# A change to a kernel

A Trainium2 kernel in raw Bass. Each change is traced through the code before it is run; then its result is given, and at the end why.

## The inputs

From the reference program:

~~~python
kernel_name = 'mk_flamingo_gated_d1_seqx_r4_95759a'
_drawn_inputs = setup_inputs
def setup_inputs(seed: int=0):
    np.random.seed(seed)
    _w = jnp.asarray
    def _rec_inputs():
        import jax
        import jax.numpy as jnp
        _rk = jax.random.key(seed)
        x = 7.22e-05 + 1 * jax.random.normal(jax.random.fold_in(_rk, 1), (16, 128, 512), jnp.float32)
        _lenS = 128 - jax.random.randint(jax.random.fold_in(_rk, 7), (16,), 0, max(1, 128 // 4) + 1, jnp.int32)
        _lenS2 = 128 - jax.random.randint(jax.random.fold_in(_rk, 8), (16,), 0, max(1, 128 // 4) + 1, jnp.int32)
        _ctx_2048P = jax.random.normal(jax.random.fold_in(_rk, 11), (16, 16, 512), jnp.float32)
        _ctx_2048c = jax.random.dirichlet(jax.random.fold_in(_rk, 511), 0.3 * jnp.ones((16,), jnp.float32), (16, 128))
        _ctx_2048t = jnp.einsum('bsk,bkd->bsd', _ctx_2048c, _ctx_2048P)
        _ctx_2048t = _ctx_2048t * jax.lax.rsqrt(jnp.mean(jnp.square(_ctx_2048t)) + 1e-12) * 0.953939
        ctx_2048 = 4.13588e-05 + 0.999923 * (_ctx_2048t + 0.3 * jax.random.normal(jax.random.fold_in(_rk, 611), (16, 128, 512), jnp.float32))
        _g = jax.random.normal(jax.random.fold_in(_rk, 9001), (2, 1), jnp.float32)
        _g = jnp.sign(_g) * jnp.maximum(jnp.abs(_g), 1.0) + (_g == 0) * 1.0
        g_xattn = _g[0]
        g_ffn = _g[1]
        return (x, ctx_2048, g_xattn, g_ffn)
    x, ctx_2048, g_xattn, g_ffn = _rec_inputs()
    def _L0_xattn_setup():
        import jax, jax.numpy as jnp
        import numpy as np
        N_HEAD = 8
        key = jax.random.key(seed)
        k1, k2, k3 = jax.random.split(key, 3)
        b, d, m = (4, 256, 512)
        c, n = (256, 512)
        q = jax.random.normal(k1, (b, d, m), dtype=jnp.float32)
        k = jax.random.normal(k2, (d // d * b, d, n), dtype=jnp.float32).reshape(b, d, n)
        v = jax.random.normal(k3, (b, c, n), dtype=jnp.float32)
        return {'q': q, 'k': k, 'v': v}
    _L0_xattn_all = _L0_xattn_setup()
    _L0_xattn_in = {k: v for k, v in _L0_xattn_all.items() if k in ()}
    del _L0_xattn_all
    def _L0_ffn_setup():
        import jax, jax.numpy as jnp
        import numpy as np
        B, S, H, E = (4, 512, 512, 8)
        key = jax.random.key(seed)
        k_x, k_wg, k_w, k_b = jax.random.split(key, 4)
        x = jax.random.normal(k_x, (B, S, H), dtype=jnp.float32)
        wg = jax.random.normal(k_wg, (H, E), dtype=jnp.float32) * (1.0 / np.sqrt(H))
        W = jax.random.normal(k_w, (E, H, H), dtype=jnp.float32) * (1.0 / np.sqrt(H))
        b = jax.random.normal(k_b, (E, H), dtype=jnp.float32) * 0.01
        return {'x': x, 'wg': wg, 'W': W, 'b': b}
    _L0_ffn_all = _L0_ffn_setup()
    _L0_ffn_in = {k: v for k, v in _L0_ffn_all.items() if k in ('wg', 'W', 'b')}
    del _L0_ffn_all
    return {'x': x, 'ctx_2048': ctx_2048, 'g_xattn': g_xattn, 'g_ffn': g_ffn, 'L0_ffn_wg': _L0_ffn_in['wg'], 'L0_ffn_W': _L0_ffn_in['W'], 'L0_ffn_b': _L0_ffn_in['b']}
def setup_inputs(seed=0):
    import zlib
    import numpy as np
    out = dict(_drawn_inputs(seed))
    spreads = {}
    factors = {'L0_ffn_b': 8.0}
    for name, (base, spread) in spreads.items():
        noise = np.random.default_rng([zlib.crc32(name.encode()), seed]).standard_normal(out[name].shape)
        drawn = base * np.exp(spread * noise) if base else spread * noise
        out[name] = jnp.asarray(drawn.astype(out[name].dtype))
    for name, factor in factors.items():
        out[name] = (out[name] * factor).astype(out[name].dtype)
    return out
~~~

## The kernel

This version passes the check below. Parts that the changes do not touch are left out, as marked.

~~~python
import concourse.bass as bass
from concourse import mybir
from contextlib import ExitStack
F32, BF16, I32, U32 = mybir.dt.float32, mybir.dt.bfloat16, mybir.dt.int32, mybir.dt.uint32
ALU = mybir.AluOpType
ACT = mybir.ActivationFunctionType
AX = mybir.AxisListType
NB, ROWS, DM = 16, 128, 512
NH, DH = 8, 16
NG, NJ = 2, 4
NC = DM // 128
STEPS = NG * NC
NP = 3
TERMS = 6
KS = TERMS * DH
KA = 128
EPS = 1e-5
NE = 8
NT = NB * ROWS
CAP = NT
TILE, ENTRY = 128, 32
NSLOT = NT // TILE + NE - 1
GROUPS = ((0, 8), (8, 12), (12, 14), (14, 16))
ROUTED = (9, 13, 15, None)
EARLY = -(-(14 * ROWS - (TILE - 1) * NE) // TILE)
PHASES = ((2, 0, EARLY), (3, EARLY, NSLOT - EARLY))
NONE = 2 * NT
REC = 2 * DM
NREC = 4
MAGIC = 1.5 * 2.0 ** 23
RING_FIRST, RING_BATCH = 33, 34
DVE_BATCH, POOL_BATCH = 2, 15
def phase_of(s):
    return next(n for n, (_, first, slots) in enumerate(PHASES) if first <= s < first + slots)
class Batch:
    def __init__(self, i, p):
        self.i, self.p = i + p // 2, p % 2
        self.b = self.i * 2 + self.p
    def known(self, b):
        return isinstance(self.b, int) and self.b == b
    def plus(self, n):
        return Batch(self.i, self.p + n) if n >= 0 else Batch(self.i - 1, self.p + n + 2)
class Chain:
    def __init__(self, eng, sem):
        self.eng, self.sem, self.base, self.n = eng, sem, 0, 0
    def add(self, op):
        op.then_inc(self.sem, 1)
        self.n += 1
    def settle(self):
        self.eng.wait_ge(self.sem, self.base + self.n)
def wait(eng, sem, value):
    if not isinstance(value, int) or value > 0:
        eng.wait_ge(sem, value)
def stand_alone(eng):
    eng.nop(nofuse=True)
class Turns:
    def __init__(self, base):
        self.base = base
        self.odd = base if isinstance(base, int) else RING_FIRST
    def at(self, n):
        return self.base + n
    def slot(self, n):
        return (self.odd + n) % 2
    def free(self, n):
        return self.base + (n - 1)
def ring_of(B):
    return Turns(B.b * RING_BATCH + RING_FIRST)
def build(nc, x_rows, x_perm, k_perm, v_t, w_t, wg_t, bias, g_attn, g_ffn, out):
    ctx = ExitStack()
    with ctx:
        def sb(name, shape, dt=F32):
            return ctx.enter_context(nc.sbuf_tensor(name, shape, dt))
        def sem(name):
            return ctx.enter_context(nc.semaphore(name))
        parts_dram = nc.dram_tensor("parts_dram", [NB, 2, NP, ROWS, DM], BF16, kind="Internal").ap()
        recs_dram = nc.dram_tensor("recs_dram", [NT, REC], F32, kind="Internal").ap()
        table_dram = nc.dram_tensor("table_dram", [NE * CAP, 2], I32, kind="Internal").ap()
# ... lines 78 to 163 left out
        ps_scores = ctx.enter_context(nc.psum_tensor("ps_scores", [128, 2, 2, DM], F32))
        ps_ring = ctx.enter_context(nc.psum_tensor("ps_ring", [128, 2, DM], F32))
        ps_pv = ctx.enter_context(nc.psum_tensor("ps_pv", [128, NG, DM], F32))
        ps_y = ps_scores[:, 0]
        ps_xt = ps_scores[:, 1]
        consts_in = sem("consts_in")
        table_set = sem("table_set")
# ... lines 171 to 199 left out
        onehot_ready, dest_ready, gate_ready = sem("onehot_ready"), sem("dest_ready"), sem("gate_ready")
# ... lines 201 to 203 left out
        tokens_in, cols_ready = sem("tokens_in"), sem("cols_ready")
        rec_in = [sem(f"rec_in{r}") for r in range(NREC)]
        f_xt_full, f_xt_ready = sem("f_xt_full"), sem("f_xt_ready")
        y_full, y_ready = sem("y_full"), sem("y_ready")
        y_stored = [sem(f"y_stored{r}") for r in range(NREC)]
        STACK_CONSTS, VALUE_CONSTS = 2, 3
        DVE_CONSTS = 20
        BIAS_CLEAR = VALUE_CONSTS + 7
        POOL_CONSTS = 14
# ... lines 213 to 215 left out
        def rounds(eng, emit, after_first=None):
            for n in range(2):
                emit(Batch(n // 2, n % 2), n > 0, False, True, True)
            start = after_first() if after_first else None
            with eng.Fori(1, 4) as i:
                for p in range(2):
                    B = Batch(i, p)
                    if start is not None:
                        start[0].base, start[0].n = (i - 1) * (2 * start[2]) + (start[1] + p * start[2]), 0
                    emit(B, True, True, True, True)
                    if start is not None:
                        assert start[0].n == start[2], (start[0].n, start[2])
            if start is not None:
                start[0].base, start[0].n = start[1] + 6 * start[2], 0
            for n in range(8, NB):
                emit(Batch(n // 2, n % 2), True, True, n + 1 < NB, n + 3 < NB)
# ... lines 232 to 245 left out
            def load_residual(B):
                wait(sp, x1_done, B.b)
                if not isinstance(B.b, int):
                    stand_alone(sp)
                sp.dma_start(x_in[:], x_rows[bass.ds(B.b, 1)].rearrange("o p m -> (o p) m")).then_inc(x_loaded, 16)
# ... lines 251 to 265 left out
            def load_weights(B):
                n = NC * NE * DM // NB
                for piece in range(2):
                    sp.dma_start(w_sb[:].rearrange("p c e n -> p (c e n)")[:, bass.ds(B.b * (2 * n) + piece * n, n)],
                                 w_t[bass.ds(B.b * 2 + piece, 1)].rearrange("o p n -> (o p) n")).then_inc(w_loaded, 16)
            def store_record(B):
                sp.wait_ge(xn2_ready, B.b + 1)
                stand_alone(sp)
                sp.dma_start(recs_dram[bass.ds(B.b * ROWS, ROWS)], rec[:, B.p]).then_inc(rec_out[B.p], 16)
# ... lines 275 to 313 left out
        def _(pool):
# ... lines 315 to 350 left out
            def rstd1(B):
                wait(pool, qn_ready, B.b)
                rstd(B, ln1_stats, mv1, rs1, ln1_rstd, float(DH))
            def rstd2(B):
                wait(pool, xn2_ready, B.b)
                rstd(B, ln2_stats, mv2, rs2, ln2_rstd, 1.0)
            def copy_values(B):
                pool.wait_ge(v_loaded, B.b * 16 + 16)
                wait(pool, pv_done, (B.b - 1) * STEPS)
                stand_alone(pool)
                chain.add(nc.gpsimd.tensor_copy(v_ones[:, B.p, :, 0, :, 0:DH], v_in[:, :, 0]))
                nc.gpsimd.tensor_copy(v_ones[:, B.p, :, 1, :, DH:2 * DH], v_in[:, :, 1]).then_inc(v_ready, 1)
            def rests(B):
                for n, (s, src) in enumerate(((1, k_in), (0, qn))):
                    pool.wait_ge(high_cast, B.b * 2 + (n + 1))
                    wait(pool, low_ready, B.b * 2)
                    nc.gpsimd.tensor_tensor(resid[:, s], src[:], parts[:, s, 0], ALU.subtract).then_inc(rest_ready, 1)
# ... lines 368 to 374 left out
            def add_attention(B):
                pool.wait_ge(high_read, B.b + 1)
                chain.add(nc.gpsimd.tensor_tensor(num[:], low_num[:], high_num[:], ALU.add))
                chain.settle()
                pool.wait_ge(recip_ready, B.b + 1)
                pool.wait_ge(x_loaded, B.b * 16 + 16)
                wait(pool, rec_out[B.p], B.i * 16)
                if not isinstance(B.b, int):
                    stand_alone(pool)
                chain.add(nc.gpsimd.tensor_tensor(num[:], num[:], den[:], ALU.mult))
                chain.settle()
                nc.gpsimd.tensor_tensor(rec[:, B.p, DM:2 * DM], num[:], x_in[:], ALU.add).then_inc(x1_done, 1)
            def split_maxima(B, g):
                if g == 1:
                    pool.wait_ge(ring_free, ring_of(B).at(1 if B.known(NB - 1) else 2))
                else:
                    pool.wait_ge(ring_free, start_turns.at(18) if B.known(0) else ring_of(B.plus(-1)).at(19))
                stand_alone(pool)
                chain.add(nc.gpsimd.tensor_copy(shift_parts[:, g, 0], shift[:, g]))
                chain.settle()
                chain.add(nc.gpsimd.tensor_tensor(shift_rest[:, g], shift[:, g], shift_parts[:, g, 0], ALU.subtract))
                chain.settle()
                if not isinstance(B.b, int):
                    stand_alone(pool)
                chain.add(nc.gpsimd.tensor_copy(shift_parts[:, g, 1], shift_rest[:, g]))
                chain.settle()
                nc.gpsimd.tensor_tensor(shift_parts[:, g, 2], shift_rest[:, g], shift_parts[:, g, 1],
                                        ALU.subtract).then_inc(shift_ready, 1)
            def load_shift(B, g):
                pool.wait_ge(shift_ready, B.b * 2 + (g + 1))
                stand_alone(pool)
                for t in range(NP):
                    pool.dma_start(q_stack[KS + t:KS + t + 1, B.p, g].rearrange("o j (c m) -> o (j c) m", c=NC),
                                 shift_parts[:, g, t]).then_inc(shift_in[g], 16)
            def store_tokens(first, last):
                for b in range(first, last):
                    pool.indirect_dma_start(table_dram, bass.IndirectOffsetOnAxis(ap=dest_i[:, b:b + 1], axis=0),
                                            entries[:, b], None).then_inc(table_out, 16)
            def spread_sums(B, g):
                pool.wait_ge(inverted, B.b * 2 + (g + 1))
                if g == 0:
                    wait(pool, recip_ready, B.b)
                stand_alone(pool)
                to = 0 if g == 0 else DH
                nc.gpsimd.tensor_copy(recip_turned[:].rearrange("p (t c) -> p t c", c=32)[:, :, to:to + DH],
                                      recip[:, g].unsqueeze(2).to_broadcast([128, DM // 32, DH])).then_inc(spread, 1)
            def read_slots(phase):
                pool.wait_ge(slots_ready, phase + 1)
                pool.wait_ge(table_out, 16 * GROUPS[PHASES[phase][0]][1])
                if phase > 0:
                    pool.wait_ge(cols_ready, phase)
                    chain.add(nc.gpsimd.iota(slot_tokens[:].rearrange("p q o -> p (q o)"), [[0, 64]], base=NONE,
                                             channel_multiplier=0))
                    chain.settle()
                pool.indirect_dma_start(slot_tokens[:].rearrange("p q o -> p (q o)"), None, table_blocks,
                                        bass.IndirectOffsetOnAxis(ap=slot_block[:, 0:1], axis=0),
                                        bounds_check=NE * CAP // ENTRY - 1, oob_is_err=False).then_inc(tokens_in, 16)
            def split_bias():
                pool.wait_ge(bias_in, 16 * 3)
                chain.add(nc.gpsimd.tensor_copy(bias_parts[:], bias_rows[:]))
                chain.settle()
                chain.add(nc.gpsimd.tensor_tensor(bias_rows[:], bias_rows[:], bias_parts[:], ALU.subtract))
                chain.settle()
                chain.add(nc.gpsimd.tensor_copy(bias_mid[:], bias_rows[:]))
                chain.settle()
                chain.add(nc.gpsimd.tensor_copy(bias_parts[32:64], bias_mid[32:64]))
                chain.settle()
                nc.gpsimd.tensor_tensor(bias_parts[64:128], bias_rows[64:128], bias_mid[64:128],
                                        ALU.subtract).then_inc(bias_split, 1)
                pool.wait_ge(bias_split, 1)
            def records_stored(batches):
                for p in range(2):
                    pool.wait_ge(rec_out[p], 16 * batches // 2)
            def gather(s):
                phase, r = phase_of(s), s % NREC
                wait(pool, y_ready, s - (NREC - 1))
                group, first, _ = PHASES[phase]
                stored, col = GROUPS[group][1] * ROWS, s - first
                pool.indirect_dma_start(recs_in[r], None, recs_dram[0:stored],
                                        bass.IndirectOffsetOnAxis(ap=token_cols[:, phase, col:col + 1], axis=0),
                                        bounds_check=stored - 1, oob_is_err=False).then_inc(rec_in[r], 16)
            def scatter(s):
                phase, r = phase_of(s), s % NREC
                col = s - PHASES[phase][1]
                pool.wait_ge(y_ready, s + 1)
                pool.indirect_dma_start(out, bass.IndirectOffsetOnAxis(ap=token_cols[:, phase, col:col + 1], axis=0),
                                        y_out[r], None,
                                        bounds_check=NT - 1, oob_is_err=False).then_inc(y_stored[r], 16)
            for n in range(3):
                B = Batch(n // 2, n % 2)
# ... lines 465 to 467 left out
                if n == 0:
                    pool.wait_ge(dve_const, VALUE_CONSTS)
                    copy_values(B)
            split_maxima(Batch(0, 0), 0)
            load_shift(Batch(0, 0), 0)
            def emit(B, prev, prev2, nxt, prep):
                if prep:
                    rstd1(B.plus(3))
                split_maxima(B, 1)
                load_shift(B, 1)
                if prev:
                    spread_sums(B.plus(-1), 1)
                    add_attention(B.plus(-1))
                if prep:
                    rests(B.plus(3))
                if prev:
                    rstd2(B.plus(-1))
                if B.known(ROUTED[0]):
                    pool.wait_ge(table_set, 16)
                    pool.wait_ge(dest_ready, 1)
                    store_tokens(0, 4)
                if B.known(ROUTED[1]):
                    pool.wait_ge(dest_ready, 2)
                    store_tokens(*GROUPS[1])
                if B.known(ROUTED[2]):
                    pool.wait_ge(dest_ready, 3)
                    store_tokens(*GROUPS[2])
                    read_slots(0)
                    records_stored(GROUPS[2][1])
                    pool.wait_ge(cols_ready, 1)
                    for s in range(NREC):
                        gather(s)
                if nxt:
                    split_maxima(B.plus(1), 0)
                    load_shift(B.plus(1), 0)
                if prep:
                    lows(B.plus(3))
                if nxt:
                    copy_values(B.plus(1))
                spread_sums(B, 0)
                if B.known(ROUTED[0]):
                    store_tokens(4, 8)
                if B.known(1):
                    split_bias()
            rounds(pool, emit, lambda: (chain, chain.n, POOL_BATCH))
            last = Batch(7, 1)
            spread_sums(last, 1)
            rstd2(last)
            for s in range(NSLOT):
                if s == 3:
                    pool.wait_ge(dest_ready, 4)
                    store_tokens(*GROUPS[3])
                    read_slots(1)
                if s + NREC == EARLY:
                    pool.wait_ge(cols_ready, 2)
                    records_stored(NB)
                scatter(s)
                if s + NREC < NSLOT:
                    gather(s + NREC)
            for r in range(NREC):
                pool.wait_ge(y_stored[r], 16 * len(range(r, NSLOT, NREC)))
        @block.scalar
        def _(act):
            act.wait_ge(consts_in, 16 * 3)
            nc.scalar.activation(gates[:, 2:4], gates[:, 0:2], ACT.Tanh).then_inc(gates_ready, 1)
            def norm1(B):
                act.wait_ge(ln1_rstd, B.b + 1)
                wait(act, rest_ready, B.b * 2)
                nc.scalar.activation(qn[:], xp_in[:], ACT.Identity, bias=rs1[:, 2:3], scale=rs1[:, 1:2]).then_inc(qn_ready, 1)
            def norm2(B):
                act.wait_ge(ln2_rstd, B.b + 1)
                nc.scalar.activation(rec[:, B.p, 0:DM], rec[:, B.p, DM:2 * DM], ACT.Identity, bias=rs2[:, 2:3],
                                     scale=rs2[:, 1:2]).then_inc(xn2_ready, 1)
            def take_rows(B):
                act.wait_ge(rows_full, B.b + 1)
                nc.scalar.copy(xt[:].rearrange("p c n -> p (c n)"), rows_bank).then_inc(rows_taken, 1)
            def cast_high(B, s):
                src, ready, value = ((qn, qn_ready, B.b + 1), (k_in, xk_in, B.b * 32 + 32))[s]
                act.wait_ge(ready, value)
                wait(act, parts_out, B.b * 16)
                nc.scalar.copy(parts[:, s, 0], src[:]).then_inc(high_cast, 1)
            def cast_mid(B):
                for n, s in enumerate((1, 0)):
                    act.wait_ge(rest_ready, B.b * 2 + (n + 1))
                    nc.scalar.copy(parts[:, s, 1], resid[:, s]).then_inc(mid_cast, 1)
            def read_low(B):
                act.wait_ge(pv_done, B.b * STEPS + NC)
                wait(act, x1_done, B.b)
                nc.scalar.mul(low_num[:], ps_pv[:, 0], low_gate[:]).then_inc(low_read, 1)
            def read_high(B):
                act.wait_ge(high_turned, B.b + 1)
                nc.scalar.mul(high_num[:], ps_pv[:, 1], high_gate[:]).then_inc(high_read, 1)
            def exp_gates(group):
                first, end = GROUPS[group]
                act.wait_ge(top_ready, group + 1)
                nc.scalar.activation(gate_exp[:, first:end], below_top[:, first:end], ACT.Exp).then_inc(gate_summed, 1)
            def evacuate(s, bank):
                act.wait_ge(f_xt_full, s + 1)
                wait(act, y_full, s - 1)
                nc.scalar.copy(f_xt[:, s % 2].rearrange("p c n -> p (c n)"), bank).then_inc(f_xt_ready, 1)
            def exps(B, k):
                for jp in range(2):
                    act.wait_ge(scores_ready, B.b * (2 * STEPS) + (2 * k + jp + 1))
                    if jp == 0:
                        wait(act, pv_done, B.b * STEPS + (k - 1))
                    nc.scalar.activation(probs[:, k % 2, 2 * jp:2 * jp + 2], ps_scores[:, jp], ACT.Exp).then_inc(exp_done, 1)
            for n in range(3):
                B = Batch(n // 2, n % 2)
# ... lines 576 to 594 left out
                            exp_gates(group)
                    if k == (5 if B.known(NB - 1) else 4) and prev:
                        norm2(B.plus(-1))
                    if k == 5:
                        read_low(B)
                    if k == 7 and prev:
                        take_rows(B.plus(-1))
            rounds(act, emit)
            read_high(Batch(7, 1))
            for s in range(NSLOT):
                if s == 3:
                    norm2(Batch(7, 1))
                    take_rows(Batch(7, 1))
                if s == 4:
                    exp_gates(3)
                evacuate(s, ps_xt[:, s % 2])
        @block.vector
        def _(dve):
            chain = Chain(dve, dve_chain)
            first_steps = [lambda: nc.vector.memset(stacks[KS:KA, 0].rearrange("p s g j m -> p (s g j m)"), 0.0),
                           lambda: nc.vector.memset(stacks[KS:KS + NP, 0, 1].rearrange("p g j m -> p (g j m)"), 1.0),
                           lambda: nc.vector.memset(v_ones[:].rearrange("p a c g j d -> p (a c g j d)"), 1.0)]
            steps = [lambda: nc.vector.memset(low_half[:], 0.0)]
            steps += [lambda j=j: nc.vector.memset(low_half[32 * j:32 * j + DH], 1.0) for j in range(NJ)]
            steps += [lambda: nc.vector.tensor_scalar(high_half[:], low_half[:], -1.0, 1.0, ALU.mult, ALU.add),
                      lambda: nc.vector.memset(bias_rows[:], 0.0),
# ... lines 621 to 628 left out
            def set_constants(steps, first):
                for n, step in enumerate(steps):
                    step().then_inc(dve_const, 1)
                    dve.wait_ge(dve_const, first + n + 1)
            def maximum(u, n, k, c):
                g, j = divmod(k, NJ)
                dve.wait_ge(ring_full, u.at(n + 1))
                nc.vector.tensor_reduce(neg_max[:, g, j, c:c + 1], ps_ring[:, u.slot(n)], AX.X, ALU.max,
                                        negate=True).then_inc(ring_free, 1)
            def take_maxima(B, u, n, g):
                dve.wait_ge(ring_full, u.at(n + 1))
                wait(dve, shift_in[g], B.b * 48)
                nc.vector.tensor_copy(shift[:, g], ps_ring[0:NJ * NC, u.slot(n), 0:128]).then_inc(ring_free, 1)
            def stats1(B):
                dve.wait_ge(xk_in, B.b * 32 + 32)
                chain.add(nc.vector.bn_stats(st1[:], xp_in[:]))
            def mean1(B):
                chain.settle()
                stand_alone(dve)
                nc.vector.bn_aggr(mv1[:], st1[:]).then_inc(ln1_stats, 1)
# ... lines 649 to 654 left out
            def invert_sums(B, g):
                dve.wait_ge((low_turned, high_turned)[g], B.b + 1)
                wait(dve, spread, B.b * 2 + (g - 1))
                at = DH if g == 0 else 0
                nc.vector.reciprocal(recip[:, g], den_turned[:, g].rearrange("p (t c) -> p t c", c=32)[:, :, at]
                                     ).then_inc(inverted, 1)
            def turn_back(B):
                dve.wait_ge(spread, B.b * 2 + 2)
                wait(dve, x1_done, B.b)
                nc.vector.transpose(den[:], recip_turned[:]).then_inc(recip_ready, 1)
            def stats2(B):
                dve.wait_ge(x1_done, B.b + 1)
                chain.add(nc.vector.bn_stats(st2[:], rec[:, B.p, DM:2 * DM]))
            def mean2(B):
                chain.settle()
                stand_alone(dve)
                nc.vector.bn_aggr(mv2[:], st2[:]).then_inc(ln2_stats, 1)
            def take_logits(B):
                dve.wait_ge(logits_full, B.b + 1)
                nc.vector.tensor_copy(logits[:, bass.ds(B.b, 1)].rearrange("p o e -> p (o e)"),
                                      rows_bank[:, 0:NE]).then_inc(logits_taken, 1)
            def wide(ap, n, e):
                return ap.unsqueeze(2).to_broadcast([128, n, e])
            def each(ap, n):
                return ap.unsqueeze(1).to_broadcast([128, n, NE])
            def find_experts(group):
                first, end = GROUPS[group]
                n, of = end - first, slice(first, end)
                dve.wait_ge(logits_taken, end)
                chain.add(nc.vector.tensor_reduce(top[:, of], logits[:, of], AX.X, ALU.max))
                chain.settle()
                chain.add(nc.vector.tensor_tensor(equal[:, of], logits[:, of], wide(top[:, of], n, NE), ALU.is_equal))
                nc.vector.tensor_tensor(below_top[:, of], logits[:, of], wide(top[:, of], n, NE),
                                        ALU.subtract).then_inc(top_ready, 1)
                chain.settle()
                chain.add(nc.vector.tensor_tensor(equal[:, of], equal[:, of], each(expert_rank[:], n), ALU.mult))
                chain.settle()
                chain.add(nc.vector.tensor_reduce(best[:, of], equal[:, of], AX.X, ALU.max))
                chain.settle()
                nc.vector.tensor_tensor(onehot[:, of], each(expert_rank[:], n), wide(best[:, of], n, NE),
                                        ALU.is_equal).then_inc(onehot_ready, 1)
            def take_ranks(group, bank):
                first, end = GROUPS[group]
                n, of = end - first, slice(first, end)
                dve.wait_ge(ranks_full, group + 1)
                chain.add(nc.vector.tensor_tensor(place[:, of], bank[:, 0:n * NE].rearrange("p (b e) -> p b e", e=NE),
                                                  each(count[:], n), ALU.add))
                chain.settle()
                chain.add(nc.vector.tensor_tensor(count[:], count[:], bank[:, n * NE:(n + 1) * NE], ALU.add))
                chain.settle()
                nc.vector.tensor_tensor(place[:, of], place[:, of], onehot[:, of], ALU.mult).then_inc(ranks_taken, 1)
                dve.wait_ge(ranks_taken, group + 1)
                chain.add(nc.vector.reduce_sum(dest_f[:, of], place[:, of], AX.X))
            def find_gates(group):
                of = slice(*GROUPS[group])
                dve.wait_ge(gate_summed, group + 1)
                chain.add(nc.vector.reduce_sum(gate_sum[:, of], gate_exp[:, of], AX.X))
                chain.settle()
                chain.add(nc.vector.reciprocal(gate_inv[:, of], gate_sum[:, of]))
                chain.settle()
                chain.add(nc.vector.tensor_scalar(entries[:, of, 1].bitcast(F32), gate_inv[:, of], gates[:, 3:4], None,
                                                  ALU.mult))
                chain.settle()
                nc.vector.tensor_copy(dest_i[:, of], dest_f[:, of]).then_inc(dest_ready, 1)
            def count_tiles(phase):
                full = -(TILE - 1) / 2 if phase == 0 else (TILE - 1) / 2
                chain.add(nc.vector.scalar_tensor_tensor(counts_n[:], expert_iota[:], -float(CAP), count[:], ALU.mult,
                                                         ALU.add))
                chain.settle()
                chain.add(nc.vector.tensor_scalar(counts_n[:], counts_n[:], full, 1.0 / TILE, ALU.add, ALU.mult))
                chain.settle()
                chain.add(nc.vector.tensor_scalar(counts_n[:], counts_n[:], MAGIC, None, ALU.add))
                chain.settle()
                chain.add(nc.vector.scalar_tensor_tensor(tiles[:], counts_n[:], MAGIC, taken[:, 0:NE], ALU.subtract,
                                                         ALU.subtract))
                chain.settle()
                chain.add(nc.vector.tensor_tensor(tri[:], up_to[:], tiles[:].unsqueeze(1).to_broadcast([128, NE, NE]),
                                                  ALU.mult))
                chain.settle()
                chain.add(nc.vector.reduce_sum(ends[:], tri[:], AX.X))
                chain.settle()
                chain.add(nc.vector.tensor_scalar(passed[:], ends[:], slot_iota[:], None, ALU.is_le))
            def find_blocks(phase):
                chain.add(nc.vector.tensor_tensor(skip[:], taken[:, 1:NE + 1], taken[:, 0:NE], ALU.subtract))
                chain.settle()
                chain.add(nc.vector.scalar_tensor_tensor(skip[:], skip[:], float(CAP // TILE), tiles[:], ALU.add,
                                                         ALU.subtract))
                chain.settle()
                chain.add(nc.vector.tensor_tensor(skip[:], skip[:], passed[:], ALU.mult))
                chain.settle()
                chain.add(nc.vector.reduce_sum(slot_f[:, 1:2], skip[:], AX.X))
                chain.settle()
                chain.add(nc.vector.scalar_tensor_tensor(slot_f[:, 1:2], slot_f[:, 1:2], taken[:, 0:1], slot_iota[:],
                                                         ALU.add, ALU.add))
                chain.settle()
                wait(dve, tokens_in, 16 * phase)
                nc.vector.scalar_tensor_tensor(slot_block[:], slot_f[:, 1:2], float(TILE // ENTRY), part[:], ALU.mult,
                                               ALU.add).then_inc(slots_ready, 1)
            def name_experts(phase):
                chain.add(nc.vector.reduce_sum(slot_f[:, 0:1], passed[:], AX.X))
                chain.settle()
                chain.add(nc.vector.tensor_scalar(expert_wide[:], slot_f[:, 0:1].to_broadcast([128, 32]), float(NE - 1),
                                                  None, ALU.min))
                chain.settle()
                chain.add(nc.vector.transpose(expert_cols[:], expert_wide[:]))
                chain.settle()
                chain.add(nc.vector.tensor_copy(slot_expert[:, phase], expert_cols[:]))
                nc.vector.tensor_scalar(choose_bias[:, phase], expert_cols[:], slot_iota[:], None,
                                        ALU.is_equal).then_inc(expert_ready, 1)
            def take_tiles(phase):
                chain.add(nc.vector.tensor_tensor(skip[:], tiles[:], ends[:], ALU.subtract))
                chain.settle()
                chain.add(nc.vector.tensor_scalar(skip[:], skip[:], float(PHASES[phase][2]), 0.0, ALU.add, ALU.max))
                chain.settle()
                chain.add(nc.vector.tensor_tensor(skip[:], skip[:], tiles[:], ALU.min))
                chain.settle()
                chain.add(nc.vector.tensor_tensor(taken[:, 0:NE], taken[:, 0:NE], skip[:], ALU.add))
                chain.settle()
            def take_columns(phase):
                dve.wait_ge(tokens_in, 16 * (phase + 1))
                chain.add(nc.vector.transpose(token_cols[:, phase], slot_tokens[:, :, 0]))
                chain.settle()
                nc.vector.transpose(gate_cols[:, phase], slot_tokens[:, :, 1].bitcast(F32)).then_inc(cols_ready, 1)
            def combine(s, bank):
                phase, r = phase_of(s), s % NREC
                col = s - PHASES[phase][1]
                dve.wait_ge(y_full, s + 1)
                wait(dve, y_stored[r], s // NREC * 16)
                nc.vector.scalar_tensor_tensor(y_out[r], bank, gate_cols[:, phase, col:col + 1],
                                               recs_in[r][:, DM:2 * DM], ALU.mult, ALU.add).then_inc(y_ready, 1)
# ... lines 785 to 807 left out
            def emit(B, prev, prev2, nxt, prep):
                u, n = ring_of(B), 0
                for k in range(STEPS):
                    for c in range(NC):
# ... lines 812 to 838 left out
                            if at == (3, 3):
                                mean2(attended)
                        if at == (6, 2):
                            turn_sums(B, 0)
                        for group in range(2):
                            if B.known(ROUTED[group]):
                                if at == (1, 1):
                                    find_experts(group)
                                if at == (4, 0):
                                    take_ranks(group, ranks_bank)
                                if at == (5, 0):
                                    find_gates(group)
                        if B.known(ROUTED[2]):
                            if at == (1, 1):
                                find_experts(2)
                            if at == (2, 0):
                                take_ranks(2, ps_ring[:, 0])
                                count_tiles(0)
                                find_blocks(0)
                            if at == (3, 0):
                                find_gates(2)
                                name_experts(0)
                                take_tiles(0)
                            if at == (6, 3):
                                take_columns(0)
                        if at == (7, 1):
                            invert_sums(B, 0)
            rounds(dve, emit, lambda: (chain, chain.n, DVE_BATCH))
            def add_attention(B):
                dve.wait_ge(high_read, B.b + 1)
                chain.add(nc.vector.tensor_tensor(num[:], low_num[:], high_num[:], ALU.add))
                chain.settle()
                dve.wait_ge(recip_ready, B.b + 1)
                dve.wait_ge(x_loaded, B.b * 16 + 16)
                dve.wait_ge(rec_out[B.p], B.i * 16)
                chain.add(nc.vector.tensor_tensor(num[:], num[:], den[:], ALU.mult))
                chain.settle()
                chain.add(nc.vector.tensor_tensor(rec[:, B.p, DM:2 * DM], num[:], x_in[:], ALU.add))
                chain.settle()
                chain.add(nc.vector.bn_stats(st2[:], rec[:, B.p, DM:2 * DM]))
            last = Batch(7, 1)
            turn_sums(last, 1)
            invert_sums(last, 1)
            turn_back(last)
            take_logits(last.plus(-1))
            add_attention(last)
            mean2(last)
            for s in range(NSLOT):
                if s == 2:
                    take_logits(last)
                    find_experts(3)
                if s == 3:
                    take_ranks(3, ps_ring[:, 1])
                    find_gates(3)
                    count_tiles(1)
                    find_blocks(1)
                if s == 4:
                    name_experts(1)
                if s == 5:
                    take_columns(1)
                combine(s, ps_y[:, s % 2])
        @block.tensor
        def _(pe):
            def scores_for_max(B, u, n, k, chunks=range(NC)):
                g, j = divmod(k, NJ)
                if j == 0 and 0 in chunks:
                    pe.wait_ge(stack_in[B.p][g], B.i * (16 * 6) + 16 * 6)
                for c in chunks:
                    wait(pe, ring_free, u.free(n + c))
                    nc.tensor.matmul(ps_ring[:, u.slot(n + c)], q_stack[0:KS, B.p, g, j, c * 128:(c + 1) * 128],
                                     k_stack[0:KS, B.p, g, j], start=True, stop=True).then_inc(ring_full, 1)
            def turn_maxima(B, u, n, g):
                pe.wait_ge(ring_free, u.free(max(n, 1)))
                nc.tensor.transpose(ps_ring[0:NJ * NC, u.slot(n), 0:128], neg_max[:, g].rearrange("p j c -> p (j c)"),
                                    identity[:]).then_inc(ring_full, 1)
            def scores(B, k, jp):
                g, c = divmod(k, NC)
                if c == 0 and jp == 0:
                    pe.wait_ge(shift_in[g], B.b * 48 + 48)
                    if B.known(0) or B.known(1):
                        pe.wait_ge(pads_in, 16)
                wait(pe, exp_done, B.b * (2 * STEPS) + (2 * k + jp - 1))
                for j in (2 * jp, 2 * jp + 1):
                    last = nc.tensor.matmul(ps_scores[:, jp, j % 2], k_stack[0:KA, B.p, g, j, c * 128:(c + 1) * 128],
                                            q_stack[0:KA, B.p, g, j], start=True, stop=True)
                last.then_inc(scores_ready, 1)
            def values(B, k):
                g, c = divmod(k, NC)
                pe.wait_ge(exp_done, B.b * (2 * STEPS) + (2 * k + 2))
                if k == 0:
                    pe.wait_ge(v_ready, B.b + 1)
                if c == 0:
                    wait(pe, (low_turned, high_read)[g], B.b)
                    if g == 0 and (not isinstance(B.b, int) or B.b > 1):
                        pe.wait_ge(logits_taken, B.b - 1)
                    if g == 1 and B.known(ROUTED[0]):
                        pe.wait_ge(ranks_taken, 1)
                    if g == 1 and B.known(ROUTED[1]):
                        pe.wait_ge(ranks_taken, 2)
                for j in range(NJ):
                    last = nc.tensor.matmul(ps_pv[32 * j:32 * j + 32, g], v_ones[:, B.p, c, g, j], probs[:, k % 2, j],
                                            start=c == 0, stop=c == NC - 1)
                last.then_inc(pv_done, 1)
            def turn_rows(B):
                pe.wait_ge(xn2_ready, B.b + 1)
                pe.wait_ge(low_turned, B.b + (1 if B.known(NB - 1) else 2))
                for c in range(NC):
                    last = nc.tensor.transpose(rows_bank[:, c * 128:(c + 1) * 128], rec[:, B.p, c * 128:(c + 1) * 128],
                                               identity[:])
                last.then_inc(rows_full, 1)
            def route(B):
                pe.wait_ge(rows_taken, B.b + 1)
                for c in range(NC):
                    last = nc.tensor.matmul(rows_bank[:, 0:NE], xt[:, c], wg_sb[:, c], start=c == 0, stop=c == NC - 1)
                last.then_inc(logits_full, 1)
            def rank(group, bank):
                first, end = GROUPS[group]
                n = end - first
                pe.wait_ge(onehot_ready, group + 1)
                for b in range(n):
                    nc.tensor.matmul(bank[:, n * NE:(n + 1) * NE], ones_bf[:], onehot[:, first + b], start=b == 0,
                                     stop=b == n - 1)
                nc.tensor.matmul(bank[:, 0:n * NE], earlier[:], onehot[:, first:end].rearrange("p b e -> p (b e)"),
                                 start=True, stop=False)
                for b in range(n - 1):
                    last = nc.tensor.matmul(bank[:, (b + 1) * NE:n * NE].rearrange("p (b e) -> p b e", e=NE), ones_bf[:],
                                            onehot[:, first + b:first + b + 1].to_broadcast([128, n - 1 - b, NE]),
                                            start=False, stop=b == n - 2)
                last.then_inc(ranks_full, 1)
            def turn_slot(s, bank):
                pe.wait_ge(rec_in[s % NREC], 16 * (s // NREC + 1))
                for c in range(NC):
                    last = nc.tensor.transpose(bank[:, c * 128:(c + 1) * 128], recs_in[s % NREC][:, c * 128:(c + 1) * 128],
                                               identity[:])
                last.then_inc(f_xt_full, 1)
            def expert(s):
                phase = phase_of(s)
                col = s - PHASES[phase][1]
                bank = ps_y[:, s % 2]
                if col == 0:
                    pe.wait_ge(expert_ready, phase + 1)
                e = nc.tensor.value_load(slot_expert[0:1, phase, col:col + 1], min_val=0, max_val=NE - 1)
                wait(pe, y_ready, s - 1)
                nc.tensor.matmul(bank, choose_bias[:, phase, col:col + 1].to_broadcast([128, 128]), bias_parts[:],
                                 start=True, stop=False)
                pe.wait_ge(f_xt_ready, s + 1)
                for c in range(NC):
                    last = nc.tensor.matmul(bank, f_xt[:, s % 2, c],
                                            w_sb[:, c, bass.ds(e, 1)].rearrange("p o n -> p (o n)"),
                                            start=False, stop=c == NC - 1)
                last.then_inc(y_full, 1)
            pe.wait_ge(pool_const, POOL_CONSTS)
            pe.wait_ge(dve_const, STACK_CONSTS)
            pe.wait_ge(consts_in, 16 * 3)
            n = 0
            for k in range(STEPS):
# ... lines 995 to 1000 left out
            def emit(B, prev, prev2, nxt, prep):
                u, n = ring_of(B), 0
                for k in range(STEPS):
# ... lines 1004 to 1021 left out
                    for group in range(2):
                        if k == 3 and B.known(ROUTED[group]):
                            pe.wait_ge(high_read, B.b)
                            rank(group, ranks_bank)
                    if k == 1 and B.known(ROUTED[2]):
# ... lines 1027 to 1031 left out
                        n += 1
                    if k == 0 and prev2:
                        route(B.plus(-2))
            pe.wait_ge(dve_const, DVE_CONSTS)
            rounds(pe, emit)
            last = Batch(7, 1)
            route(last.plus(-1))
            values(last, STEPS - 1)
            pe.wait_ge(w_loaded, 16 * NB)
            pe.wait_ge(bias_split, 1)
            turn_slot(0, ps_xt[:, 0])
            for s in range(NSLOT):
                if s == 2:
                    turn_rows(last)
                if s + 1 < NSLOT:
                    wait(pe, f_xt_ready, s)
                    turn_slot(s + 1, ps_xt[:, (s + 1) % 2])
                if s == 2:
                    route(last)
                expert(s)
                if s == 2:
                    rank(3, ps_ring[:, 1])
def kernel(x, ctx_2048, g_xattn, g_ffn, L0_ffn_wg, L0_ffn_W, L0_ffn_b):
    import numpy as np
    import concourse.bacc as bacc
    from concourse import mybir as mb
    from concourse.bass_utils import run_bass_kernel_spmd as run
    x = np.ascontiguousarray(x)
    c = np.ascontiguousarray(ctx_2048)
    def feature_first(a):
        return a.reshape(NB, NJ, NG, DH, DM).transpose(0, 3, 2, 1, 4).reshape(NB, ROWS, DM)
    arrays = {
        "x_rows": x,
        "x_perm": feature_first(x),
        "k_perm": feature_first(c),
        "v_t": c.reshape(NB, NJ, NG, DH, NC, 128).transpose(0, 5, 4, 2, 1, 3).reshape(NB, 128, DM),
        "w_t": np.asarray(L0_ffn_W).transpose(2, 0, 1).reshape(NC, 128, NE * DM).transpose(1, 0, 2)
               .reshape(128, NB, NC * NE * DM // NB).transpose(1, 0, 2),
        "wg_t": np.asarray(L0_ffn_wg).reshape(NC, 128, NE).transpose(1, 0, 2).reshape(128, NC * NE),
        "bias": np.asarray(L0_ffn_b).reshape(NE * DM),
        "g_attn": np.asarray(g_xattn).reshape(1),
        "g_ffn": np.asarray(g_ffn).reshape(1),
    }
    arrays = {name: np.ascontiguousarray(a) for name, a in arrays.items()}
    nc = bacc.Bacc("TRN2", target_bir_lowering=False, num_devices=1)
    args = {name: nc.dram_tensor(name, a.shape, mb.dt.from_np(a.dtype), kind="ExternalInput").ap()
            for name, a in arrays.items()}
    out = nc.dram_tensor("out", [NT, DM], F32, kind="ExternalOutput").ap()
    build(nc, out=out, **args)
    r = run(nc, [arrays], core_ids=[0])
    return r.results[0]["out"].reshape(NB, ROWS, DM)
~~~

## The check

Each version is built for the chip and then run in the instruction-level simulator with its race detector on. The run must end, and the outputs must be finite and agree with the reference within bounds. A version can fail by a data race, a semaphore race, a deadlock, NaN or inf, wrong values, a read of memory that it has not written, or a refusal by the build. The simulator fills memory that was never written with NaN and refuses most reads of bytes that still belong to an earlier tile. The race detector takes semaphore waits and drains, with what follows from them, as order. Queue order serves between TensorE's matmuls and transposes, except in the row-tile case below; on another engine it does not order a compute instruction's write after an earlier compute instruction's read, whatever the distance. It also counts as data races, when nothing orders them, two engines on one PSUM bank and 32-partition quadrant, reads included; two matmuls from different row tiles of one tiling mode into one bank and quadrant; and two Pool instructions in which different Q7 cores both read or both write the same 16 partitions, the cores being counted from each operand's start partition. A wait on an engine's compute instruction covers its earlier compute instructions. Most reads of SBUF or PSUM bytes last written under another tensor's name are refused, padding included.

## Change 1, to the kernel above

~~~diff
--- before.py
+++ after.py
@@ -22,8 +22,11 @@
 NSLOT = NT // TILE + NE - 1
 GROUPS = ((0, 8), (8, 12), (12, 14), (14, 16))
 ROUTED = (9, 13, 15, None)
-EARLY = -(-(14 * ROWS - (TILE - 1) * NE) // TILE)
-PHASES = ((2, 0, EARLY), (3, EARLY, NSLOT - EARLY))
+def full_tiles(batches):
+    return -(-(batches * ROWS - (TILE - 1) * NE) // TILE)
+PHASES = ((1, 0, full_tiles(12)), (2, full_tiles(12), full_tiles(14) - full_tiles(12)),
+          (3, full_tiles(14), NSLOT - full_tiles(14)))
+FIRST_LATE = PHASES[2][1]
 NONE = 2 * NT
 REC = 2 * DM
 NREC = 4
@@ -477,26 +480,18 @@
                 load_shift(B, 1)
                 if prev:
                     spread_sums(B.plus(-1), 1)
+                    if B.known(ROUTED[2]):
+                        pool.wait_ge(dest_ready, 3)
+                        store_tokens(*GROUPS[2])
                     add_attention(B.plus(-1))
                 if prep:
                     rests(B.plus(3))
                 if prev:
                     rstd2(B.plus(-1))
-                if B.known(ROUTED[0]):
-                    pool.wait_ge(table_set, 16)
-                    pool.wait_ge(dest_ready, 1)
-                    store_tokens(0, 4)
-                if B.known(ROUTED[1]):
-                    pool.wait_ge(dest_ready, 2)
-                    store_tokens(*GROUPS[1])
                 if B.known(ROUTED[2]):
-                    pool.wait_ge(dest_ready, 3)
-                    store_tokens(*GROUPS[2])
-                    read_slots(0)
-                    records_stored(GROUPS[2][1])
-                    pool.wait_ge(cols_ready, 1)
                     for s in range(NREC):
                         gather(s)
+                    read_slots(1)
                 if nxt:
                     split_maxima(B.plus(1), 0)
                     load_shift(B.plus(1), 0)
@@ -506,21 +501,39 @@
                     copy_values(B.plus(1))
                 spread_sums(B, 0)
                 if B.known(ROUTED[0]):
-                    store_tokens(4, 8)
+                    pool.wait_ge(table_set, 16)
+                    pool.wait_ge(dest_ready, 1)
+                if isinstance(B.b, int) and ROUTED[0] <= B.b < ROUTED[0] + 4:
+                    store_tokens(2 * (B.b - ROUTED[0]), 2 * (B.b - ROUTED[0]) + 2)
+                if B.known(ROUTED[1]):
+                    pool.wait_ge(dest_ready, 2)
+                    store_tokens(*GROUPS[1])
+                if B.known(ROUTED[1] + 1):
+                    read_slots(0)
+                    records_stored(GROUPS[1][1])
+                    pool.wait_ge(cols_ready, 1)
                 if B.known(1):
                     split_bias()
             rounds(pool, emit, lambda: (chain, chain.n, POOL_BATCH))
             last = Batch(7, 1)
             spread_sums(last, 1)
             rstd2(last)
-            for s in range(NSLOT):
-                if s == 3:
+            for s in range(FIRST_LATE):
+                if s + NREC == PHASES[1][1]:
+                    pool.wait_ge(cols_ready, 2)
+                    records_stored(GROUPS[2][1])
+                if s == 4:
                     pool.wait_ge(dest_ready, 4)
                     store_tokens(*GROUPS[3])
-                    read_slots(1)
-                if s + NREC == EARLY:
-                    pool.wait_ge(cols_ready, 2)
-                    records_stored(NB)
+                scatter(s)
+                if s + NREC < FIRST_LATE:
+                    gather(s + NREC)
+            read_slots(2)
+            records_stored(NB)
+            pool.wait_ge(cols_ready, 3)
+            for s in range(FIRST_LATE, FIRST_LATE + NREC):
+                gather(s)
+            for s in range(FIRST_LATE, NSLOT):
                 scatter(s)
                 if s + NREC < NSLOT:
                     gather(s + NREC)
@@ -604,8 +617,9 @@
             for s in range(NSLOT):
                 if s == 3:
                     norm2(Batch(7, 1))
+                if s == 4:
                     take_rows(Batch(7, 1))
-                if s == 4:
+                if s == 5:
                     exp_gates(3)
                 evacuate(s, ps_xt[:, s % 2])
         @block.vector
@@ -717,7 +731,7 @@
                 chain.settle()
                 nc.vector.tensor_copy(dest_i[:, of], dest_f[:, of]).then_inc(dest_ready, 1)
             def count_tiles(phase):
-                full = -(TILE - 1) / 2 if phase == 0 else (TILE - 1) / 2
+                full = -(TILE - 1) / 2 if phase < 2 else (TILE - 1) / 2
                 chain.add(nc.vector.scalar_tensor_tensor(counts_n[:], expert_iota[:], -float(CAP), count[:], ALU.mult,
                                                          ALU.add))
                 chain.settle()
@@ -848,19 +862,29 @@
                                     take_ranks(group, ranks_bank)
                                 if at == (5, 0):
                                     find_gates(group)
+                        if B.known(ROUTED[1]):
+                            if at == (5, 2):
+                                count_tiles(0)
+                            if at == (6, 0):
+                                find_blocks(0)
+                            if at == (6, 3):
+                                name_experts(0)
+                            if at == (7, 0):
+                                take_tiles(0)
                         if B.known(ROUTED[2]):
+                            if at == (0, 2):
+                                take_columns(0)
                             if at == (1, 1):
                                 find_experts(2)
                             if at == (2, 0):
                                 take_ranks(2, ps_ring[:, 0])
-                                count_tiles(0)
-                                find_blocks(0)
+                                find_gates(2)
                             if at == (3, 0):
-                                find_gates(2)
-                                name_experts(0)
-                                take_tiles(0)
-                            if at == (6, 3):
-                                take_columns(0)
+                                count_tiles(1)
+                                find_blocks(1)
+                            if at == (4, 0):
+                                name_experts(1)
+                                take_tiles(1)
                         if at == (7, 1):
                             invert_sums(B, 0)
             rounds(dve, emit, lambda: (chain, chain.n, DVE_BATCH))
@@ -883,19 +907,19 @@
             take_logits(last.plus(-1))
             add_attention(last)
             mean2(last)
+            take_columns(1)
             for s in range(NSLOT):
-                if s == 2:
+                if s == 3:
                     take_logits(last)
                     find_experts(3)
-                if s == 3:
+                if s == 4:
                     take_ranks(3, ps_ring[:, 1])
                     find_gates(3)
-                    count_tiles(1)
-                    find_blocks(1)
-                if s == 4:
-                    name_experts(1)
-                if s == 5:
-                    take_columns(1)
+                    count_tiles(2)
+                    find_blocks(2)
+                    name_experts(2)
+                if s == FIRST_LATE:
+                    take_columns(2)
                 combine(s, ps_y[:, s % 2])
         @block.tensor
         def _(pe):
@@ -1041,15 +1065,17 @@
             pe.wait_ge(bias_split, 1)
             turn_slot(0, ps_xt[:, 0])
             for s in range(NSLOT):
+                if s + 1 < NSLOT and s + 1 != FIRST_LATE:
+                    wait(pe, f_xt_ready, s)
+                    turn_slot(s + 1, ps_xt[:, (s + 1) % 2])
+                if s == 3:
+                    route(last)
+                expert(s)
+                if s + 1 == FIRST_LATE:
+                    turn_slot(s + 1, ps_xt[:, (s + 1) % 2])
                 if s == 2:
                     turn_rows(last)
-                if s + 1 < NSLOT:
-                    wait(pe, f_xt_ready, s)
-                    turn_slot(s + 1, ps_xt[:, (s + 1) % 2])
-                if s == 2:
-                    route(last)
-                expert(s)
-                if s == 2:
+                if s == 3:
                     rank(3, ps_ring[:, 1])
 def kernel(x, ctx_2048, g_xattn, g_ffn, L0_ffn_wg, L0_ffn_W, L0_ffn_b):
     import numpy as np
~~~

### Trace

1. The diff, hunk by hunk.
 - Constants: `EARLY` goes; `full_tiles`, a three-entry `PHASES` and `FIRST_LATE` come in.
 - Pool `emit`, first part: group 2's `store_tokens` moves before `add_attention` in batch 15. The first four gathers stay there, followed by `read_slots(1)`.
 - Pool `emit`, end: group 0 is stored two batches at a time (9 to 12), group 1 in batch 13, and `read_slots(0)` with its waits in batch 14.
 - Pool tail: loop to `FIRST_LATE`, `read_slots(2)`, four gathers, then the rest.
 - Act tail: `take_rows` at s=4, `exp_gates(3)` at s=5.
 - DVE: `count_tiles` rule, phase 0 in batches 13 and 15, phase 1 in batch 15 and the tail, phase 2 in the tail.
 - PE tail: `turn_rows`, `route`, `rank` and `turn_slot(7)` reordered.

2. Numbers. NSLOT = 23. `full_tiles(12)` = ceil(520/128) = 5 and `full_tiles(14)` = ceil(776/128) = 7. PHASES = ((1,0,5),(2,5,2),(3,7,16)) and FIRST_LATE = 7. With eight experts each losing at most 127 rows, 12 batches give at least 5 full tiles and 14 give at least 7. `take_tiles(0)` takes exactly 5, so at least 2 remain for phase 1. Rounding (c - 63.5)/128 is a floor, and `phase < 2` now applies it to both early phases. The last keeps the ceiling, so the values are consistent.

3. Are the phase-indexed buffers wide enough? `token_cols`, `gate_cols`, `slot_expert` and `choose_bias` are declared in omitted lines that the diff does not alter. Their phase extent is not printed, so this stays unknown.

4. Counts on `table_out`. Batches 9, 10, 11, 12 store 0-1, 2-3, 4-5, 6-7, and batch 13 stores 8-11. That is 12 stores when `read_slots(0)` waits for 16*12 in batch 14. Two more precede `read_slots(1)` (16*14) and two more `read_slots(2)` (16*16). Each wait equals the total issued, so a later DMA cannot fill an earlier count.

5. Can a store to `table_dram` meet a table read? Group 2's stores follow `pool.wait_ge(cols_ready, 1)` from batch 14, and cols_ready 1 follows `tokens_in`. Group 3's stores at s=4 follow `cols_ready` 2, waited at s=1 (s+4 = 5). Both are ordered.

6. Does batch 14's `cols_ready` wait deadlock? DVE reaches `take_columns(0)` only in batch 15 at (0,2). Pool has by then issued `split_maxima(15,0)`, `load_shift(15,0)`, `copy_values(15)` and `spread_sums(14,0)`, so PE has `shift_in[0]` and `v_ready` for batch 15. Pool still owes `spread_sums(14,1)`, needed by `turn_back(14)`, whose position is in the omitted DVE lines. `values(14,7)` needs both last exps, and the tail shows `route` and then that call following `emit`. So `turn_sums(14,1)` belongs in batch 15, and `turn_back` comes after it and an inversion. Printed lines give no wait in this cycle, though the exact place is unseen.

7. Batch 15, Pool blocked on `dest_ready` 3 before `add_attention(14)`. DVE produces it at (2,0) from `take_ranks(2)` and `find_gates(2)`. PE ranks at k=1 after `find_experts(2)` at (1,1). `spread_sums(14,1)` is before the wait, so `turn_back` is fed. `stats2(14)` needs x1_done 15; its place is omitted, but `mean2` is printed at (3,3). `exp_gates(2)` on Act is also partly omitted; it needs only top_ready 3, and is listed ahead of the k=5 `norm2`. No cycle is shown. Old code waited for `gate_summed` at (3,0), so this is tighter by four DVE steps.

8. DVE scratch reuse. `count_tiles(0)` leaves `passed` unsettled, but `find_blocks` settles before reading it. `name_experts(0)` reads it settled; `take_tiles(0)` settles every write to `taken`. `find_blocks(1)` overwrites `slot_block` after `tokens_in` 16, and phase 2 after 32. `expert_cols` is rewritten only after later chain waits, which cover the `choose_bias` read. `find_gates(2)` copies `dest_f` after settles that cover its reduction.

9. `slot_tokens` reuse: `read_slots(1)` waits for cols_ready 1, then iota, settle, DMA; `read_slots(2)` waits for 2. `cols_ready` is raised by the second transpose after the first has settled. So neither iota meets a live read.

10. `gate_cols` on DVE: `take_columns` does not settle its last transpose, and `combine` reads it. The Trainium skill's VectorE page says queue position does not make a read after a write safe. For s=5, `gather(5)` follows Pool's cols_ready 2, then `rec_in[1]`, `turn_slot(5)`, `expert(5)`, `y_full` 6. For s=7, `gather(7)` follows cols_ready 3. For s=0, cols_ready 1. Each `combine` is ordered by its `y_full` wait.

11. Records. `records_stored(12)` waits for 96 per parity; batch 12's store follows `add_attention(12)`, which already waited for 96. For 14 batches it is 112, and batch 14's Pool step and batch 15's DVE step both wait for 112 first. No later store fills either count. Gathers name only rows below `stored`, apart from later stores.

12. First gathers now run after `rstd2(14)`, where formerly cols_ready 1 (DVE (6,3)) held them. If `recs_in` shares bytes with another buffer, that earlier start matters; its declaration is omitted. `rstd2(14)` itself follows pv_done of batch 14 through `x1_done`, so batch 14's PE work is finished.

13. Tail, PE against Act. s=2: `turn_slot(3)`, `expert(2)`, `turn_rows` waits for xn2_ready 16, which Act gives at s=3 after `evacuate(2)`. s=3: `turn_slot(4)` needs `gather(4)` (Pool s=0); `route` needs `take_rows`, which Act runs at s=4 after `evacuate(3)`, whose `turn_slot(3)` is done. `expert(3)` has f_xt_ready 4. `rank(3)` needs onehot 4 from DVE s=3, which needs only `route` and `combine(2)`.

14. s=4: DVE `find_gates(3)` needs Act's s=5 `exp_gates(3)`, after `evacuate(4)`, which needs turn_slot(4) and y_full 3. Both exist. Pool at s=4 waits for dest_ready 4 having issued gathers 4, 5, 6, so PE can run to `expert(6)`.

15. s=6: PE runs `expert(6)` before `turn_slot(7)`, so combine(6) and scatter(6) proceed. Pool then issues `read_slots(2)`; DVE at s=7 takes columns; gathers 7 to 10 need at most y_ready 7. `turn_slot(7)` writes ps_xt bank 1, read by `evacuate(5)`; `expert(6)` waited for f_xt_ready 7. Last trip: gather(22) at s=18 needs y_ready 19, supplied by scatter(18)'s wait. No hang and no bank overlap.

16. `rows_bank` in the tail: DVE's `take_logits(14)` precedes `mean2(last)`, thus xn2_ready 16, which `turn_rows` awaits. `route(last)` follows rows_taken. Act and DVE reads are ordered.

17. Weighing: no printed line fails. The riskiest new access is the iota over `slot_tokens` in `read_slots(1)`, closed by `pool.wait_ge(cols_ready, phase)`. What remains is the unseen placement of `turn_back`, `stats2` and `exp_gates(2)`, with deadlock the leading alternative, then buffer widths. A pass is expected.

Verdict before the run: it passes the check (chance of passing: 77 in 100).

### Result

The version passed the check. It also gave the right result on a Trainium2 chip.

## Why change 1 passed

A near version deadlocked:

~~~text
DeadlockException: Deadlock detected!
simulate(): machine quiescent with 13 timeline(s) still parked — deadlock:
  Core 0: PE waits for PL, PL waits for DVE, DVE waits for PE.
  The program has branches, so an instruction said to be still to come may never run.
  Core 0: PE is stuck at I-7406 (Matmult, kernel.py:995): rec_in3 (Sem167) is 16 and must be >= 32. PL I-1901 (DMACopy, kernel.py:456) would add 16, but comes 9 instructions after I-1885, where PL is stuck; 3 more instructions would add to it.
[cut]
~~~

From that version to this one:

~~~diff
--- before.py
+++ after.py
@@ -1066,5 +1066,5 @@
             turn_slot(0, ps_xt[:, 0])
             for s in range(NSLOT):
-                if s + 1 < NSLOT:
+                if s + 1 < NSLOT and s + 1 != FIRST_LATE:
                     wait(pe, f_xt_ready, s)
                     turn_slot(s + 1, ps_xt[:, (s + 1) % 2])
@@ -1072,4 +1072,6 @@
                     route(last)
                 expert(s)
+                if s + 1 == FIRST_LATE:
+                    turn_slot(s + 1, ps_xt[:, (s + 1) % 2])
                 if s == 2:
                     turn_rows(last)
~~~

The tail of the PE stream could have hung at slot 7, as the near version did. FIRST_LATE is 7, and slot 7 belongs to the last phase. `gather(7)` comes after Pool's `read_slots(2)` and `pool.wait_ge(cols_ready, 3)`, both behind `scatter(6)`, which needs y_ready 7. That comes from `combine(6)`, which needs y_full 7 from `expert(6)`.

The near version issued `turn_slot(7)` before `expert(6)`. `turn_slot(7)` waits for `rec_in[3]` at 16 * (7 // 4 + 1) = 32. The message shows PE stuck on rec_in3 at 16, needing 32, with Pool waiting for DVE and DVE for PE. Pool's stuck instruction is likely the y_ready wait of `scatter(6)`, and DVE's the y_full wait of `combine(6)`; the message names neither semaphore.

This version skips the early call with `s + 1 != FIRST_LATE` and makes it after `expert(s)`. The skipped `wait(pe, f_xt_ready, s)` is not missed: `expert(6)` has waited for f_xt_ready 7, so `evacuate(5)` has left ps_xt bank 1.

The rule comes from the code's waits, confirmed by the message: an in-order stream must issue the work that a later gather depends on before it waits for that gather. The version also gave the right result on a chip.

The trace in hindsight. Step 15 decided it: `expert(6)` runs before `turn_slot(7)`, so `combine(6)` and `scatter(6)` can proceed, and the bank is already free.

Step 12 is false in "so batch 14's PE work is finished": `turn_rows(14)` waits for xn2_ready 15, after `rstd2(14)`, and the tail still issues `route(last.plus(-1))`. Batch 14's score and value matmuls are finished there.

Step 17 names the iota in `read_slots(1)` as the riskiest new access and ties the chance of deadlock to unseen lines; the near version's failure was at the slot 7 boundary, in printed lines.

Steps 3, 6, 7 and 12 rested partly on left-out lines. The pass settles their doubts for this build: phase widths, the places of `turn_back`, `stats2` and `exp_gates(2)`, and the earlier gathers.

To carry over. When a phase's first gather is moved behind the previous phase's last scatter, check that the in-order PE stream issues that last slot's matmuls before it waits for the new gather, and that a skipped bank wait is covered by another.
